# A change to a kernel

A Trainium2 kernel in raw Bass. Each change is traced through the code before it is run; then its result is given, and at the end why.

## The inputs

From the reference program:

~~~python
kernel_name = 'mk_prb_d1_jaxref_r8_b5fa3d'
~~~

The reference program's inputs, by name, type and shape:

~~~text
L0_attn_x: float32 [16, 256, 256]
L0_attn_gamma: float32 [256]
L0_attn_beta: float32 [256]
L0_attn_W1: float32 [128, 256]
L0_attn_b1: float32 [128]
L0_attn_W2: float32 [64, 128]
L0_attn_b2: float32 [64]
L0_attn_W3: float32 [1, 64]
L0_attn_b3: float32 [1]
L0_attn_Wqkv: float32 [192, 256]
L0_attn_bqkv: float32 [192]
L0_attn_Wout: float32 [256, 64]
L0_attn_bout: float32 [256]
L0_ffn_router: float32 [256, 8]
L0_ffn_w_up_gate: float32 [8, 256, 352]
L0_ffn_w_down: float32 [8, 176, 256]
L0_ffn_shared_w_up_gate: float32 [256, 1408]
L0_ffn_shared_w_down: float32 [704, 256]
~~~

## The kernel

This version passes the check below. Parts that the changes do not touch are left out, as marked.

~~~python
import concourse.bass as bass
from concourse import mybir
from contextlib import ExitStack
def lsn_attention_moe_block(
    nc: bass.Bass,
    x_d: bass.AP,
    gamma_d: bass.AP,
    beta_d: bass.AP,
    w1t_d: bass.AP,
    b1_d: bass.AP,
    w2t_d: bass.AP,
    b2_d: bass.AP,
    w3_d: bass.AP,
    b3_d: bass.AP,
    wqkvt_d: bass.AP,
    bqkv_d: bass.AP,
    woutt_d: bass.AP,
    bout_d: bass.AP,
    router_d: bass.AP,
    wug_d: bass.AP,
    wdn_d: bass.AP,
    swug_d: bass.AP,
    swdn_d: bass.AP,
    out_d: bass.AP,
):
# ... lines 26 to 31 left out
    ds = bass.ds
    P = 128
    NB, S, D = x_d.shape
    DC = D // P
    NT = NB * S // P
    HALVES = S // P
    F1, G2 = w2t_d.shape
    KD = woutt_d.shape[0]
    HEADS, HD = 32, KD // 32
    TOPK = max(1, int(S * 0.1))
    ROUNDS = (TOPK + 7) // 8
    EPS = 1e-5
    SCALE = float(HD) ** -0.5
    E = router_d.shape[1]
    TOKENS = NB * S
    CAP = -(-TOKENS * 2 * 5 // (E * 4))
    SLOTS = E * CAP
    I = wdn_d.shape[1]
# ... lines 50 to 52 left out
    JC = (J - TAIL) // P
# ... lines 54 to 64 left out
    CT = 4
# ... lines 66 to 72 left out
    kv_dram = nc.dram_tensor("kv_rows", (TOKENS, 2 * KD), f32, kind="Internal").ap()
    slot_dram = nc.dram_tensor("slot_inputs", (SLOTS, D), f32, kind="Internal").ap()
    xn_dram = nc.dram_tensor("xn_rows", (P, TOKENS // P, D), f32, kind="Internal").ap()
    yslot_dram = nc.dram_tensor("slot_outputs", (SLOTS, D), f32, kind="Internal").ap()
    ctx = ExitStack()
    with ctx:
        def sb(name, shape, dt=f32):
            return ctx.enter_context(nc.sbuf_tensor(name, shape, dt))
        def sem(name):
            return ctx.enter_context(nc.semaphore(name))
        xT1 = sb("xT1", [P, DC, TOKENS])
        qao = sb("qao", [P, NT, KD])
# ... lines 85 to 92 left out
        bout = sb("bout", [P, D])
# ... lines 94 to 99 left out
        slot_get = sb("slot_get", [P, NT, 2], u32)
        slot_put = sb("slot_put", [P, NT * 2], u32)
        ARENA = 39584
        arena = sb("arena", [P, ARENA])
        arena_at = nc.sbuf_base - 4 * ARENA
        taken = [0]
        def halves(name, n, *dims):
            pair = []
            for half in ("high", "low"):
                pair.append(nc.alloc_sbuf_tensor_at(f"{name}_{half}", [P, *dims], f32r, offset=arena_at + 4 * taken[0]))
                part(n)
            return pair
        def under(n, *dims):
            taken[0] -= n
            return part(n, *dims)
        def part(n, *dims):
            at = taken[0]
            taken[0] = at + n
            assert taken[0] <= ARENA
            view = arena[:, at:at + n]
            if len(dims) == 1:
                return view.rearrange("p (a b) -> p a b", a=dims[0])
            if len(dims) == 2:
                return view.rearrange("p (a b c) -> p a b c", a=dims[0], b=dims[1])
            return view
        h_both = part(2 * TOKENS, 2)
        hneg, hb = (h_both[:, k:k + 1, :].rearrange("p o n -> p (o n)") for k in range(2))
        rows_base = taken[0]
        r1 = part(R1 * STEP_ROWS * S, R1, STEP_ROWS)
        taken[0] += 4096
        attn_base = taken[0]
        kvg = part(2 * TOPK * 2 * KD, 2, TOPK)
        prod_at = taken[0]
        prod = part(TOPK * KD, TOPK)
        taken[0] = prod_at
        pve = part(TOPK * (KD + HEADS), TOPK)
        sc = part(TOPK * HEADS, TOPK)
        z1 = part(S)
        z_both = part(HALVES * S, HALVES)
        z0, z_late = (z_both[:, h:h + 1, :].rearrange("p o n -> p (o n)") for h in range(HALVES))
        h_now = [part(2 * S, 2), sb("h_now1", [P, 2, S])[:, :, :]]
        hneg_now, hb_now = ([h[:, k:k + 1, :].rearrange("p o n -> p (o n)") for h in h_now] for k in range(2))
        pair_end = taken[0]
        KEPT = ARENA - NT * D
        assert pair_end <= KEPT
        taken[0] = KEPT
        xn1 = part(NT * D, NT)
        taken[0] = KEPT
        r2 = part(R2 * 2 * 512, R2)
        top8 = sb("top8", [P, ROUNDS, 8])
        idx8 = sb("idx8", [P, ROUNDS, 8], u32)
        gidx = sb("gidx", [P, 2, ROUNDS * 8], u32)
        smax = sb("smax", [P, HEADS])
        srec = sb("srec", [P, HEADS])
        off_diag = sb("off_diag", [P, HALVES, S])
        taken[0] = rows_base + R1 * STEP_ROWS * S
        kvs = part(HALVES * 2 * KD, HALVES)
        zeros = part(SLOTS // P * D // NB)
        assert taken[0] <= attn_base
        taken[0] = attn_base
        w1t = part(DC * F1, DC)
        wqkvt = part(DC * 3 * KD, DC)
        bqkv = part(3 * KD)
        xn1s = part(HALVES * D, HALVES)
        xn2s = part(HALVES * D, HALVES)
        xT1s = part(DC * S, DC)
        xn2T = part(DC * S, DC)
        stats = part(2 * HALVES * 6, 2, HALVES)
        mv = part(2 * HALVES * 2, 2, HALVES)
        veps = part(2 * HALVES, 2)
# ... lines 170 to 175 stand in the diff
        besti = part(NT * E, NT).bitcast(u32)
        expert = part(NT * 2, NT)
        dlog = part(NT)
        edlog = part(NT)
        eden = part(NT)
        hot = [part(NT * E, NT) for _ in range(2)]
        hots = part(NT * E, NT)
        filled = part(NT * E, NT)
        base = part(NT * E, NT)
        hotpos = [part(NT * E, NT) for _ in range(2)]
        pos = part(NT * 2, NT)
        posc = part(NT * 2, NT)
        slotf = part(NT * 2, NT)
        over = part(NT * 2, NT)
        valid = part(NT * 2, NT)
        assert taken[0] <= attn_base + 2 * TOPK * 2 * KD
        taken[0] = 0
        xe = [part(2 * D, 2) for _ in range(XE)]
        wug_r, wdn_r, wug, wdn = [], [], [], []
        for i in range(2):
            wug_r.append(halves(f"wug{i}", DC * 2 * I, DC, 2 * I))
            wug.append(under(DC * 2 * I, DC))
            wdn_r.append(halves(f"wdn{i}", 2 * D, 2, D))
            wdn.append(under(2 * D, 2))
        assert taken[0] <= 2 * TOKENS
        xTe_r = [halves(f"xTe{i}", DC * 256, DC, 256) for i in range(AHEAD + 1)]
        sge = [part(2 * 256, 2) for _ in range(2)]
        hTe_r = [halves(f"hTe{i}", 2 * 256, 2, 256) for i in range(BEHIND)]
        oute = [part(2 * D, 2) for _ in range(2)]
        experts_end = taken[0]
        swdn_r = halves("swdn", (JC + 1) * D, JC + 1, D)
        swdn = under((JC + 1) * D, JC + 1)
        assert taken[0] <= attn_base
        taken[0] = KEPT
        swug_r = halves("swug", DC * 2 * J, DC, 2 * J)
        swug = under(DC * 2 * J, DC)
        xT_r = [halves("xT0", DC * 512, DC, 512)]
        taken[0] = 0
        resid = part(CT * D, CT)
        xnb = part(CT * D, CT)
        hTs_r = [halves(f"hTs{i}", 512, 512) for i in range(RING)]
        xT_r.append(halves("xT1", DC * 512, DC, 512))
        ys = [part(CT * 2 * D, CT, 2) for _ in range(2)]
        fin = [part(CT * D, CT) for _ in range(2)]
        assert taken[0] <= experts_end
        xstage = sb("xstage", [P, HALVES, D])
        istage = sb("istage", [P, HALVES * 2], u32)
        sgs = [xstage[:, :, :].rearrange("p h d -> p (h d)"), off_diag[:, :, :].rearrange("p h s -> p (h s)")]
        sge.append(xstage[:, :, :])
        ps = ctx.enter_context(nc.psum_tensor("ps", [P, 8, 512], f32))
        ps_t1 = ps[:, 0, :].rearrange("p (c s) -> p c s", c=DC)
        ps_t2 = ps[:, 1, :].rearrange("p (c s) -> p c s", c=DC)
        ps_h = ps[:, 2, 0:S]
        ps_qkv = ps[:, 3, :].rearrange("p (h n) -> p h n", h=HALVES)
        ps_logit = ps[:, 4, 0:HALVES * E].rearrange("p (h n) -> p h n", h=HALVES)
        ps_before = ps[:, 7, 0:NT * E].rearrange("p (t e) -> p t e", e=E)
        ps_count = ps[:, 7, NT * E:2 * NT * E].rearrange("p (t e) -> p t e", e=E)
        PS2 = 3
        def ps_l2(n):
            return ps[:, 2 * (n % PS2):2 * (n % PS2) + 2, :]
        ps_hneg = [ps[:, 7, i * S:(i + 1) * S] for i in range(2)]
        ps_sim = ps[:, 6, :].rearrange("p (h n) -> p h n", h=HALVES)
        def ps_xt(g):
            bank = (7, 4)[g] if g < 2 else 6 + g % 2
            return ps[:, bank, :].rearrange("p (c n) -> p c n", c=DC)
        def ps_gate(g):
            return ps[0:IM, 2 * (g % 2), 0:256]
        def ps_up(g):
            return ps[0:IM, 2 * (g % 2) + 1, 0:256]
        def ps_tail(g):
            return ps[:, 2 * (g % 2), 256:512]
        def ps_down(g):
            return ps[:, 4 + g % 2, :].rearrange("p (n d) -> p n d", n=2)
        first_loaded = sem("first_loaded")
        late_loaded = sem("late_loaded")
        x_loaded = sem("x_loaded")
        made = sem("made")
        ln_step = [sem(f"ln{r + 1}_step") for r in range(2)]
        rstd_ready = [sem(f"rstd{r + 1}_ready") for r in range(2)]
        logits_ready = sem("logits_ready")
        logits_saved = sem("logits_saved")
        t1_ready = sem("t1_ready")
        t2_ready = sem("t2_ready")
        xT1s_ready = sem("xT1s_ready")
        xn2T_ready = sem("xn2T_ready")
        h_ready = sem("h_ready")
        h_saved = sem("h_saved")
        qkv_ready = sem("qkv_ready")
# ... lines 264 to 269 stand in the diff
        hot_ready = sem("hot_ready")
        dlog_ready = sem("dlog_ready")
        exp_routed = sem("exp_routed")
        counts_ready = sem("counts_ready")
        route_done = sem("route_done")
        scattered = sem("scattered")
        r1_dve = sem("r1_dve")
        r1_act = sem("r1_act")
        l2_done = sem("l2_done")
        r2_done = sem("r2_done")
        l3_done = sem("l3_done")
        batch_copied = sem("batch_copied")
        batch_moved = sem("batch_moved")
        sim_taken = sem("sim_taken")
        topk_step = sem("topk_step")
        idx_ready = sem("idx_ready")
        gathered = [sem(f"gathered{h}") for h in range(HALVES)]
        attn_step = sem("attn_step")
        exp_ready = sem("exp_ready")
        xe_loaded = [sem(f"xe_loaded{i}") for i in range(XE)]
        wug_loaded = [sem(f"wug_loaded{i}") for i in range(2)]
        wdn_loaded = [sem(f"wdn_loaded{i}") for i in range(2)]
        xn_spilled = sem("xn_spilled")
        we_high = [sem(f"we_high{i}") for i in range(2)]
        we_low = [sem(f"we_low{i}") for i in range(2)]
        xt_done = sem("xt_done")
        xt_high = sem("xt_high")
        xt_low = sem("xt_low")
        gu_done = sem("gu_done")
        silu_done = sem("silu_done")
        mul_done = sem("mul_done")
        h_high = sem("h_high")
        h_low = sem("h_low")
        down_done = sem("down_done")
        down_copied = sem("down_copied")
        y_stored = [sem(f"y_stored{i}") for i in range(2)]
        pads_zeroed = sem("pads_zeroed")
        swug_loaded = sem("swug_loaded")
        swdn_loaded = sem("swdn_loaded")
        sgu_done = sem("sgu_done")
        ssilu_done = sem("ssilu_done")
        smul_done = sem("smul_done")
        shigh_done = sem("shigh_done")
        slow_done = sem("slow_done")
        shared_high = sem("shared_high")
        shared_split = sem("shared_split")
        xT_high = sem("xT_high")
        xT_low = sem("xT_low")
        aoT_high = sem("aoT_high")
        aoT_low = sem("aoT_low")
        aoT_done = sem("aoT_done")
        sdown_done = sem("sdown_done")
        ys_gathered = [[sem(f"ys_gathered{i}{half}") for half in ("front", "back")] for i in range(2)]
        resid_loaded = sem("resid_loaded")
        resid_ready = sem("resid_ready")
        prep_step = sem("prep_step")
        out_ready = sem("out_ready")
        down_taken = sem("down_taken")
        out_stored = [sem(f"out_stored{i}") for i in range(2)]
        START = 1
        started = [*ln_step, logits_ready, logits_saved, t1_ready, t2_ready, xT1s_ready, xn2T_ready, h_saved, qkv_ready, qkv_saved, kv_stored,
                   xT1_kept]
        FIRST_CONSTS, LATE_CONSTS = 16 * (5 + 2 * DC), 16 * 7
        LN = [3 * HALVES + 2, 3 * HALVES + 1]
        TS = 3 * ROUNDS - 1
        FOLDS = (12, 6, 3, 2, 1)
        SUBBED, PV_DONE = 4, 5
        AS = PV_DONE + len(FOLDS) + 2
        MADE = 11 + HALVES
# ... lines 339 to 344 stand in the diff
        GROUPS = BSTEPS // 2
        COPY, MOVE = 17, 20
        def dve_rows(s):
            return (6, 7, 6, 3, 3, 7, 5, 4, 5, 2, 7, 6, 2, 2, 3, 6)[s % STEPS]
        passed = {name: sem(f"{name}_passed") for name in ("dve", "pe", "pool")}
        def wait_alone(eng, name, what, value):
            eng.wait_ge(what, value)
            eng.sem_inc(passed[name], 1)
        UG_HIGH = {GPE * e - 3: e for e in range(1, E)}
        UG_LOW = {GPE * e - 2: e for e in range(1, E)}
        DN_HIGH = {GPE * e: e for e in range(1, E)}
        DN_LOW = {GPE * e + 1: e for e in range(1, E)}
        ALL = GB * (E // 2)
        EXP_AT = 0
        SWUG_HIGH, SWUG_LOW = {29: 0, 31: 1}, {32: 0, 34: 1}
        SWDN_HIGH, SWDN_LOW = 34, 37
        EXP_GROUP = {5: NT - 4, 23: NT - 3}
        TOKENS_HIGH, TOKENS_LOW = 36, 38
        EXP_SLOT = {10: NT - 2, 33: NT - 1}
        def expert_gate_up(i):
            return [(wug[i], *(h[:, :, :] for h in wug_r[i]))]
        def expert_down(i):
            return [(wdn[i][rows, m, :], *(h[rows, m, :] for h in wdn_r[i])) for m, rows in enumerate((slice(0, IM), slice(TAIL, 2 * TAIL)))]
        def expert_activations(g):
            return [(rows, sge[g % 3][rows, m, :], *(h[rows, m, :] for h in hTe_r[g % BEHIND]))
                    for m, rows in enumerate((slice(0, IM), slice(TAIL, 2 * TAIL)))]
        def slot_rows(m):
            return slice(0, P) if m < JC else slice(KD, KD + TAIL)
        def ps_heads():
            return ps[0:KD, 3, :]
        def ps_out(n, tiles=1):
            return ps[:, 4 + n:4 + n + tiles, 0:D]
        block = ctx.enter_context(nc.Block())
        @block.sync
        def _(sp):
            def load_x(b):
                sp.dma_start(xn1[:, ds(b * HALVES, HALVES), :], x_t[:, ds(b * HALVES, HALVES), :]).then_inc(x_loaded, 16)
            def load_const(dst, src, done):
                sp.dma_start(dst, src).then_inc(done, 16)
            load_x(0)
            for s in started:
                sp.sem_inc(s, START)
            load_const(router[:, :, :], router_d.rearrange("(c p) f -> p c f", p=P), first_loaded)
            load_const(w1t[:, :, :], w1t_d.rearrange("(c p) f -> p c f", p=P), first_loaded)
            for c in range(DC):
                load_const(gamma[:, c:c + 1], gamma_d[c * P:(c + 1) * P].rearrange("(p o) -> p o", o=1), first_loaded)
            for c in range(DC):
                load_const(beta[:, c:c + 1], beta_d[c * P:(c + 1) * P].rearrange("(p o) -> p o", o=1), first_loaded)
            sp.wait_ge(x_loaded, 16)
            load_x(1)
            load_const(wqkvt[:, :, :], wqkvt_d.rearrange("(c p) f -> p c f", p=P), first_loaded)
            load_const(b1[:, :], b1_d.rearrange("(p o) -> p o", o=1), first_loaded)
            load_const(bqkv[:, :], bqkv_d.partition_broadcast(P), first_loaded)
            load_const(w2t[:, :], w2t_d, late_loaded)
            sp.wait_ge(x_loaded, 32)
            load_x(2)
            load_const(b2[0:G2, :], b2_d.rearrange("(p o) -> p o", o=1), late_loaded)
            load_const(b2[G2:2 * G2, :], b2_d.rearrange("(p o) -> p o", o=1), late_loaded)
            load_const(b3[:, :], b3_d.partition_broadcast(P), late_loaded)
            load_const(bout[:, :], bout_d.partition_broadcast(P), late_loaded)
            sp.wait_ge(made, 1)
            load_const(w3win[0:G2, 32:33], w3_d.rearrange("o g -> g o"), late_loaded)
            load_const(w3win[G2:2 * G2, 33:34], w3_d.rearrange("o g -> g o"), late_loaded)
            LOADS = 4
            sp.wait_ge(x_loaded, 48)
            load_x(3)
            sp.wait_ge(made, 2)
            zv = slot_dram.rearrange("(k p n) d -> p k (n d)", k=NB, p=P)
            def store_batch(b):
                sp.dma_start(zv[:, ds(b, 1), :].rearrange("p k n -> p (k n)"), zeros).then_inc(slots_zeroed, 16)
                sp.wait_ge(ln_step[0], START + (b + 1) * LN[0])
                sp.dma_start(xn_dram[:, ds(b * HALVES, HALVES), :], xn1[:, ds(b * HALVES, HALVES), :]).then_inc(xn_spilled, 16)
                sp.wait_ge(qkv_saved, START + b * 2 + 2)
                sp.dma_start(kv_dram[ds(b * S, S), :].rearrange("(h p) n -> p h n", p=P), kvs)\
                  .then_inc(kv_stored, 16)
            with sp.Fori(0, NB - LOADS) as b:
                sp.wait_ge(x_loaded, b * 16 + 16 * LOADS)
                load_x(b + LOADS)
                store_batch(b)
            with sp.Fori(NB - LOADS, NB) as b:
# ... lines 425 to 437 stand in the diff
            def load_gate_up(e):
                sp.dma_start(wug[e % 2], wug_d[ds(e, 1), :, :].rearrange("o (c p) m -> p (o c) m", p=P)).then_inc(wug_loaded[e % 2], 16)
            def load_down(e):
                raw = wdn[e % 2]
                sp.dma_start(raw[0:IM, 0, :], wdn_d[ds(e, 1), 0:IM, :].rearrange("o p d -> p (o d)"))\
                  .then_inc(wdn_loaded[e % 2], 16)
                sp.dma_start(raw[TAIL:2 * TAIL, 1, :], wdn_d[ds(e, 1), IM:I, :].rearrange("o p d -> p (o d)"))\
                  .then_inc(wdn_loaded[e % 2], 16)
            def load_slots(g):
                sp.dma_start(xe[g % XE], expert_rows(slot_dram, g)).then_inc(xe_loaded[g % XE], 16)
            def store_group(g):
                sp.wait_ge(down_copied, g + 1)
                sp.dma_start(expert_rows(yslot_dram, g), oute[g % 2]).then_inc(y_stored[g % 2], 16)
            for e in range(2):
                load_gate_up(e)
                load_down(e)
            sp.wait_ge(scattered, 16 * 2 * NT)
            for g in range(XE):
                load_slots(g)
            SPLIT = 4
            SWUG_LOAD = 5
            SWDN_LOAD = SWUG_LOAD + 2 * DC * SPLIT
            WIDTH = 2 * J // SPLIT
            def load_shared_gate_up(c, j):
                sp.dma_start(swug[:, c, j * WIDTH:(j + 1) * WIDTH], swug_d[c * P:(c + 1) * P, j * WIDTH:(j + 1) * WIDTH])\
                  .then_inc(swug_loaded, 16)
            def load_shared_down(m):
                if m < JC:
                    sp.dma_start(swdn[:, m, :], swdn_d[m * P:(m + 1) * P, :]).then_inc(swdn_loaded, 16)
                else:
                    sp.dma_start(swdn[0:KD, JC, :], woutt_d).then_inc(swdn_loaded, 16)
                    sp.dma_start(swdn[KD:KD + TAIL, JC, :], swdn_d[JC * P:J, :]).then_inc(swdn_loaded, 16)
            for g in range(ALL):
                if g + XE < ALL:
                    sp.wait_ge(xt_done, g + 1)
                    load_slots(g + XE)
                if g >= BEHIND:
                    store_group(g - BEHIND)
                if g == SWUG_LOAD:
                    sp.wait_ge(l3_done, NB * GROUPS)
                if SWUG_LOAD <= g < SWDN_LOAD and (g - SWUG_LOAD) % 2 == 0:
                    load_shared_gate_up(*divmod((g - SWUG_LOAD) // 2, SPLIT))
                if SWDN_LOAD <= g <= SWDN_LOAD + JC:
                    load_shared_down(g - SWDN_LOAD)
                if g % GPE == GPE - 1 and g // GPE + 2 < E:
                    sp.wait_ge(gu_done, g + 1)
                    load_gate_up(g // GPE + 2)
                if g % GPE == BEHIND - 1 and 0 < g // GPE < E - 1:
                    sp.wait_ge(down_done, g - BEHIND + 1)
                    load_down(g // GPE + 1)
            def load_resid(c):
                if c:
                    sp.wait_ge(resid_ready, 2 * c - 1)
                sp.dma_start(resid, x_t[:, c * CT:(c + 1) * CT, :]).then_inc(resid_loaded, 16)
                sp.dma_start(xnb, xn_dram[:, c * CT:(c + 1) * CT, :]).then_inc(resid_loaded, 16)
            def store_output(c, b):
                if c < NCH - 1:
                    sp.wait_ge(prep_step, c * PREP + (b + 1) * CT)
                else:
                    sp.wait_ge(out_ready, b + 1)
                sp.dma_start(out_t[:, c * CT + 2 * b:c * CT + 2 * b + 2, :], fin[c % 2][:, 2 * b:2 * b + 2, :]).then_inc(out_stored[c % 2], 16)
            sp.wait_ge(xt_done, ALL)
            load_resid(0)
            for g in range(ALL - BEHIND, ALL):
                store_group(g)
            for c in range(NCH):
                if c + 1 < NCH:
                    load_resid(c + 1)
                for b in range(2):
                    store_output(c, b)
            for i in range(2):
                sp.wait_ge(out_stored[i], 32 * (NCH // 2))
        @block.gpsimd
        def _(pool):
            nc.gpsimd.memset(w3win[:, :], 0.0).then_inc(made, 1)
            nc.gpsimd.memset(zeros, 0.0).then_inc(made, 1)
            nc.gpsimd.memset(ident[:, :], 0.0).then_inc(made, 1)
            nc.gpsimd.memset(earlier[:, :], 1.0).then_inc(made, 1)
            nc.gpsimd.memset(ones[:, :], 1.0).then_inc(made, 1)
            nc.gpsimd.memset(neg_half, -0.5).then_inc(made, 1)
            nc.gpsimd.memset(off_diag[:, :, :], 1.0).then_inc(made, 1)
            pool.wait_ge(made, 7)
            nc.gpsimd.affine_select(out=ident[:, :], in_=ident[:, :], compare_op=ALU.not_equal, fill=1.0, base=0,
                                    pattern=[[-1, P]], channel_multiplier=1).then_inc(made, 1)
            nc.gpsimd.affine_select(out=earlier[:, :], in_=earlier[:, :], compare_op=ALU.is_gt, fill=0.0, base=0,
                                    pattern=[[1, P]], channel_multiplier=-1).then_inc(made, 1)
            nc.gpsimd.iota(iota8[:, :], pattern=[[1, E]], base=0, channel_multiplier=0,
                           allow_small_or_imprecise_dtypes=True).then_inc(made, 1)
            nc.gpsimd.iota(batch_row[:, :], pattern=[[S, NB]], base=0, channel_multiplier=0,
                           allow_small_or_imprecise_dtypes=True).then_inc(made, 1)
            for h in range(HALVES):
                nc.gpsimd.affine_select(out=off_diag[:, h, :], in_=off_diag[:, h, :], compare_op=ALU.not_equal, fill=0.0,
                                        base=P * h, pattern=[[-1, S]], channel_multiplier=1).then_inc(made, 1)
            def inverse_root(b, r):
                pool.wait_ge(ln_step[r], START + b * LN[r] + (2 * HALVES + 1))
                nc.gpsimd.tensor_tensor(rstd[:, r, :], veps[:, r, :], neg_half, ALU.pow).then_inc(rstd_ready[r], 1)
            inverse_root(0, 0)
            with pool.Fori(0, NB - 1) as b:
                inverse_root(b + 1, 0)
                inverse_root(b, 1)
            inverse_root(NB - 1, 1)
            pool.wait_ge(kv_stored, START + 16 * NB)
            pool.wait_ge(slots_zeroed, 16 * NB)
# ... lines 541 to 555 stand in the diff
                    held[what.name] = count
                    wait_alone(pool, "pool", what, count)
            def gather_turn(t, r):
                if t == NT - 4:
                    return l2_done, NB * BSTEPS - BSTEPS + GATHER_AT + r * (BSTEPS - GATHER_AT) // TOPK
                if t == NT - 1 and r >= IN_GROUPS:
                    return sgu_done, 1 + (r - IN_GROUPS) // 2
                return gu_done, GATHER_GROUP[t] + r * 5 // 8
            def gather_tile(b, h, first, paced, rows=range(TOPK)):
                t = b * HALVES + h
                wait_alone(pool, "pool", idx_ready, t + 1)
                if not first:
                    wait_alone(pool, "pool", attn_step, (t - 2) * AS + PV_DONE)
# ... lines 569 to 574 stand in the diff
                        out=kvg[:, h, r, :], out_offset=None, in_=kv_dram,
                        in_offset=bass.IndirectOffsetOnAxis(ap=gidx[:, h, r:r + 1], axis=0)).then_inc(gathered[h], 16)
            def split_expert(parts, loaded, count, done):
                pool.wait_ge(loaded, count)
                for i, (raw, high, low) in enumerate(parts):
                    nc.gpsimd.tensor_copy(high, raw).then_inc(we_high[0], 1)
                    wait_alone(pool, "pool", we_high[0], done + (i + 1))
                    nc.gpsimd.tensor_tensor(low, raw, high.bitcast(f32), ALU.subtract).then_inc(we_low[0], 1)
                    wait_alone(pool, "pool", we_low[0], done + (i + 1))
            def zero_pads():
                pool.wait_ge(l2_done, NB * BSTEPS)
                for high, low in (*wdn_r, *hTe_r):
                    nc.gpsimd.memset(high[0:TAIL, 1, :].bitcast(f32), 0.0).then_inc(pads_zeroed, 1)
                    nc.gpsimd.memset(low[0:TAIL, 1, :].bitcast(f32), 0.0).then_inc(pads_zeroed, 1)
            def add_residual(c):
                pool.wait_ge(resid_loaded, (c + 1) * 32)
                if c >= 2:
                    pool.wait_ge(out_stored[c % 2], c // 2 * 32)
                nc.gpsimd.tensor_tensor(fin[c % 2], resid, xnb, ALU.add).then_inc(resid_ready, 1)
                pool.wait_ge(resid_ready, 2 * c + 1)
                nc.gpsimd.tensor_tensor(fin[c % 2], fin[c % 2], bout[:, :].unsqueeze(1).to_broadcast([P, CT, D]), ALU.add)\
# ... lines 596 to 615 stand in the diff
            split_expert(expert_down(0), wdn_loaded[0], 32, 1)
            zero_pads()
            gather_tile(NB - 2, 1, False, 0)
            gather_tile(NB - 1, 0, False, 0)
            gather_tile(NB - 1, 1, False, 0, range(IN_GROUPS + 7))
            add_residual(0)
            gather_tile(NB - 1, 1, False, 0, range(IN_GROUPS + 7, TOPK))
            def output_turn(c, i):
                if c == 0:
                    return 4 + i * 3 // 4
                return (10, 15, 20, 25, 30, 36, 42)[c - 1] + i * 5 // 8
            def gather_outputs(c):
                if c == 0:
                    pool.wait_ge(down_done, ALL)
                    pool.wait_ge(y_stored[0], 16 * ALL // 2)
                    pool.wait_ge(y_stored[1], 16 * ALL // 2)
                if c >= 2:
                    pool.wait_ge(prep_step, (c - 1) * PREP)
                for n in range(CT):
                    for k in range(2):
                        hold(sgu_done, output_turn(c, 2 * n + k))
                        pool.indirect_dma_start(
                            out=ys[c % 2][:, n, k, :], out_offset=None, in_=yslot_dram,
                            in_offset=bass.IndirectOffsetOnAxis(ap=slot_get[:, c * CT + n, k:k + 1], axis=0))\
                            .then_inc(ys_gathered[c % 2][n // 2], 16)
            for c in range(NCH):
                if c:
                    add_residual(c)
                gather_outputs(c)
        @block.tensor
        def _(pe):
            pe.wait_ge(made, MADE)
            def transpose_first(b):
                pe.wait_ge(ln_step[0], START + b * LN[0] + (LN[0] - 1))
                pe.wait_ge(xT1_kept, START + b)
                for h in range(HALVES):
                    for c in range(DC):
                        last = nc.tensor.transpose(ps_t1[:, c, h * P:(h + 1) * P], xn1s[:, h, c * P:(c + 1) * P], ident[:, :])
                last.then_inc(t1_ready, 1)
            def router_logits(b):
                pe.wait_ge(xT1s_ready, START + b + 1)
                pe.wait_ge(logits_saved, START + b)
                for h in range(HALVES):
                    for c in range(DC):
                        last = nc.tensor.matmul(ps_logit[:, h, :], xT1s[:, c, h * P:(h + 1) * P], router[:, c, :],
                                                start=(c == 0), stop=(c == DC - 1))
                last.then_inc(logits_ready, 1)
            def transpose_second(b):
                pe.wait_ge(ln_step[1], START + b * LN[1] + LN[1])
                pe.wait_ge(xn2T_ready, START + b * DC)
                for h in range(HALVES):
                    for c in range(DC):
                        last = nc.tensor.transpose(ps_t2[:, c, h * P:(h + 1) * P], xn2s[:, h, c * P:(c + 1) * P], ident[:, :])
                last.then_inc(t2_ready, 1)
            def project(b):
                pe.wait_ge(xn2T_ready, START + b * DC + DC)
                pe.wait_ge(h_saved, START + b * 2)
                for c in range(DC):
                    last = nc.tensor.matmul(ps_h, w1t[:, c, :], xn2T[:, c, :], start=(c == 0), stop=(c == DC - 1))
                last.then_inc(h_ready, 1)
                pe.wait_ge(qkv_saved, START + b * 2)
                for h in range(HALVES):
                    for c in range(DC):
                        last = nc.tensor.matmul(ps_qkv[:, h, 0:3 * KD], xn2T[:, c, h * P:(h + 1) * P], wqkvt[:, c, :],
                                                start=(c == 0), stop=(c == DC - 1))
                last.then_inc(qkv_ready, 1)
            transpose_first(0)
            pe.wait_ge(first_loaded, FIRST_CONSTS)
            router_logits(0)
            with pe.Fori(0, NB - 1) as b:
                transpose_first(b + 1)
# ... lines 687 to 761 left out
            def down(g):
# ... lines 763 to 770 left out
                for n in range(2):
                    for m, rows in enumerate((slice(0, IM), slice(0, P))):
                        last = products(ps_down(g)[:, n, :], [h[rows, m, n * P:(n + 1) * P] for h in hTe_r[g % BEHIND]],
                                        [h[rows, m, :] for h in wdn_r[i % 2]], m == 0, m == 1)
# ... lines 775 to 834 left out
        def _(act):
            act.wait_ge(made, 5)
            nc.scalar.activation(smax[:, 0:1], ones[:, 0:1], ACT.Copy)
            def keep_first(b):
                act.wait_ge(ln_step[0], START + b * LN[0] + (LN[0] - 1))
                nc.scalar.activation(xn1[:, ds(b * HALVES, HALVES), :], xn1s, ACT.Copy).then_inc(ln_step[0], 1)
# ... lines 841 to 843 left out
                nc.scalar.activation(xT1[:, :, ds(b * S, S)], ps_t1, ACT.Copy).then_inc(xT1_kept, 1)
# ... lines 845 to 857 left out
            def keep_second(b, ahead=0):
# ... lines 859 to 866 left out
                nc.scalar.activation(hneg[:, ds(b * S, S)], ps_h, ACT.Copy, scale=-1.0).then_inc(h_saved, 1)
                nc.scalar.activation(hb[:, ds(b * S, S)], ps_h, ACT.Identity, bias=b1[:, 0:1]).then_inc(h_saved, 1)
            keep_first(0)
            act.wait_ge(first_loaded, FIRST_CONSTS)
            with act.Fori(0, NB - 1) as b:
# ... lines 872 to 892 left out
            def exp_scores(t):
                act.wait_ge(attn_step, t * AS + SUBBED)
                nc.scalar.activation(pve[:, :, KD:KD + HEADS], sc, ACT.Exp, scale=SCALE).then_inc(exp_ready, 1)
# ... lines 896 to 949 left out
            def activations_high(g):
                act.wait_ge(mul_done, g + 1)
                for rows, h, high, low in expert_activations(g):
# ... lines 953 to 976 left out
            def slot_silu(q):
                m = q % SM
                rows = slot_rows(m)
# ... lines 980 to 984 left out
                nc.scalar.activation(sgs[q % 2][rows], ps[:, 2 * (q % 2), :] if m < JC else ps[0:TAIL, 2, :], ACT.Silu).then_inc(ssilu_done, 1)
            def slot_high(q):
                rows = slot_rows(q % SM)
                act.wait_ge(smul_done, q + 1)
                nc.scalar.activation(hTs_r[q % RING][0][rows, :], sgs[q % 2][rows], ACT.Copy).then_inc(shigh_done, 1)
            def heads_high(c):
                act.wait_ge(aoT_done, c + 1)
                nc.scalar.activation(hTs_r[(c * SM + JC) % RING][0][0:KD, :], ps_heads(), ACT.Copy).then_inc(aoT_high, 1)
# ... lines 993 to 1009 left out
        def _(dve):
            def tokens(b, h):
                return xn1[:, ds(b * HALVES + h, 1), :].rearrange("p o d -> p (o d)")
# ... lines 1013 to 1032 left out
            def save_logits(b):
                dve.wait_ge(logits_ready, START + b + 1)
                nc.vector.tensor_copy(logits[:, ds(b * HALVES, HALVES), :], ps_logit).then_inc(logits_saved, 1)
            def save_projections(b):
                dve.wait_ge(qkv_ready, START + b + 1)
                nc.vector.tensor_tensor(qao[:, ds(b * HALVES, HALVES), :], ps_qkv[:, :, 0:KD],
                                        bqkv[:, 0:KD].unsqueeze(1).to_broadcast([P, HALVES, KD]), ALU.add).then_inc(qkv_saved, 1)
                dve.wait_ge(kv_stored, START + b * 16)
                nc.vector.tensor_tensor(kvs, ps_qkv[:, :, KD:3 * KD],
                                        bqkv[:, KD:3 * KD].unsqueeze(1).to_broadcast([P, HALVES, 2 * KD]), ALU.add)\
                    .then_inc(qkv_saved, 1)
            def copy_batch(b, i):
                nc.vector.tensor_copy(h_now[i], h_both[:, :, ds(b * S, S)]).then_inc(batch_copied, 1)
# ... lines 1046 to 1071 left out
            with dve.Fori(1, NB - 1) as b:
# ... lines 1073 to 1086 left out
            def route(s):
# ... lines 1088 to 1123 left out
                if s == 15:
                    link(nc.vector.tensor_scalar(posc, pos, float(CAP - 1), None, ALU.min))
                    link(nc.vector.tensor_scalar(valid, pos, float(CAP), None, ALU.is_lt))
                    link(nc.vector.tensor_scalar(over, pos, float(CAP), float(2 * SLOTS), ALU.is_ge, ALU.mult))
                    link(nc.vector.scalar_tensor_tensor(slotf, expert, float(CAP), posc, ALU.mult, ALU.add))
                    link(nc.vector.tensor_copy(slot_get[:, :, :], slotf))
                    link(nc.vector.tensor_tensor(slot_put[:, :].rearrange("p (t k) -> p t k", k=2), slotf, over, ALU.add))
# ... lines 1131 to 1154 left out
            def topk_rows(t, h, b):
                dve.wait_ge(topk_step, t * TS + TS)
                nc.vector.tensor_scalar(gidx[:, h, :], idx8[:, :, :].rearrange("p r k -> p (r k)"), batch_row[:, ds(b, 1)], None, ALU.add)\
                    .then_inc(idx_ready, 1)
            def weigh(t, h, n, first=False):
                if not first:
                    dve.wait_ge(attn_step, t * AS)
                dve.wait_ge(gathered[h], n * (16 * TOPK))
                nc.vector.tensor_tensor(prod, kvg[:, h, :, 0:KD], qao[:, ds(t, 1), :].to_broadcast([P, TOPK, KD]), ALU.mult)\
# ... lines 1164 to 1172 left out
            def less_max(t):
                dve.wait_ge(attn_step, t * AS + 3)
                nc.vector.tensor_tensor(sc, sc, smax[:, :].unsqueeze(1).to_broadcast([P, TOPK, HEADS]), ALU.subtract)\
                    .then_inc(attn_step, 1)
            def times_values(t, h):
                dve.wait_ge(exp_ready, t + 1)
                nc.vector.tensor_tensor(pve[:, :, 0:KD].rearrange("p r (h d) -> p r h d", d=2),
                                        kvg[:, h, :, KD:2 * KD].rearrange("p r (h d) -> p r h d", d=2),
                                        pve[:, :, KD:KD + HEADS].unsqueeze(3).to_broadcast([P, TOPK, HEADS, 2]), ALU.mult)\
                    .then_inc(attn_step, 1)
            def fold(t, i):
                n = FOLDS[i]
                rows = TOPK - sum(FOLDS[:i])
                dve.wait_ge(attn_step, t * AS + (PV_DONE + i))
                nc.vector.tensor_tensor(pve[:, 0:n, :], pve[:, 0:n, :], pve[:, rows - n:rows, :], ALU.add).then_inc(attn_step, 1)
            def invert(t):
                dve.wait_ge(attn_step, t * AS + (AS - 2))
                nc.vector.reciprocal(srec[:, :], pve[:, 0, KD:KD + HEADS]).then_inc(attn_step, 1)
            def scale(t):
                dve.wait_ge(attn_step, t * AS + (AS - 1))
                nc.vector.tensor_tensor(qao[:, ds(t, 1), :].rearrange("p o (h d) -> p (o h) d", d=2),
                                        pve[:, 0, 0:KD].rearrange("p (h d) -> p h d", d=2),
                                        srec[:, :].unsqueeze(2).to_broadcast([P, HEADS, 2]), ALU.mult).then_inc(attn_step, 1)
# ... lines 1196 to 1267 left out
            def gate_times_up(g):
                dve.wait_ge(silu_done, g + 1)
                for (rows, h, high, low), up in zip(expert_activations(g), (ps_up(g), ps_tail(g)[TAIL:2 * TAIL])):
                    last = nc.vector.tensor_tensor(h, h, up, ALU.mult)
                last.then_inc(mul_done, 1)
            def activations_low(g):
                dve.wait_ge(h_high, g + 1)
                for rows, h, high, low in expert_activations(g):
# ... lines 1276 to 1286 left out
            ATTENTION_SLOT = {q: (t, i) for t, slots in ((NT - 2, (0, 1, 6, 7, 12, 13, 18, 19)), (NT - 1, (24, 25, 30, 31, 36, 37, 42, 43)))
                              for i, q in enumerate(slots)}
# ... lines 1289 to 1339 left out
            def slot_times_up(q):
                m = q % SM
                rows, bank = slot_rows(m), 2 * (q % 2) + 1 if m < JC else 2
                dve.wait_ge(ssilu_done, q + 1)
                nc.vector.tensor_tensor(sgs[q % 2][rows], sgs[q % 2][rows], ps[rows, bank, :], ALU.mult).then_inc(smul_done, 1)
            def slot_low(q):
                rows = slot_rows(q % SM)
                high, low = hTs_r[q % RING]
                dve.wait_ge(shigh_done, q + 1)
                nc.vector.tensor_tensor(low[rows, :], sgs[q % 2][rows], high[rows, :].bitcast(f32), ALU.subtract).then_inc(slow_done, 1)
            def heads_low(c):
                high, low = hTs_r[(c * SM + JC) % RING]
                dve.wait_ge(aoT_high, c + 1)
                nc.vector.tensor_tensor(low[0:KD, :], ps_heads(), high[0:KD, :].bitcast(f32), ALU.subtract).then_inc(aoT_low, 1)
# ... lines 1354 to 1403 left out
def kernel(**inputs):
# ... lines 1405 to 1410 left out
    for name, transposed in _INS:
# ... lines 1412 to 1414 left out
        elif name.endswith("up_gate"):
            g = a.reshape(a.shape[:-1] + (2, a.shape[-1] // 2))
            main, tail = g[..., :-64], g[..., -64:]
            a = _np.concatenate([p.reshape(a.shape[:-1] + (-1,)) for p in (main, tail)], axis=-1)
        a = _np.ascontiguousarray(a)
        arrays[f"in_{name}_dram"] = a
        args.append(nc.dram_tensor(f"in_{name}_dram", a.shape, _mybir.dt.from_np(a.dtype), kind="ExternalInput").ap())
    for i, (shape, dtype) in enumerate(_OUTS):
        dt = _mybir.dt.from_np(_np.dtype(dtype))
        args.append(nc.dram_tensor(f"out_{i}_dram", shape, dt, kind="ExternalOutput").ap())
# ... lines 1425 to 1428 left out
~~~

## The check

Each version is built for the chip and then run in the instruction-level simulator with its race detector on. The run must end, and the outputs must be finite and agree with the reference within bounds. A version can fail by a data race, a semaphore race, a deadlock, NaN or inf, wrong values, a read of memory that it has not written, or a refusal by the build. The simulator fills memory that was never written with NaN and refuses most reads of bytes that still belong to an earlier tile. The race detector takes semaphore waits and drains, with what follows from them, as order. Queue order serves between TensorE's matmuls and transposes, except in the row-tile case below; on another engine it does not order a compute instruction's write after an earlier compute instruction's read, whatever the distance. It also counts as data races, when nothing orders them, two engines on one PSUM bank and 32-partition quadrant, reads included; two matmuls from different row tiles of one tiling mode into one bank and quadrant; and two Pool instructions in which different Q7 cores both read or both write the same 16 partitions, the cores being counted from each operand's start partition. A wait on an engine's compute instruction covers its earlier compute instructions. Most reads of SBUF or PSUM bytes last written under another tensor's name are refused, padding included.

## Change 1, to the kernel above

~~~diff
--- before.py
+++ after.py
@@ -170,6 +170,14 @@
         rstd = part(2 * HALVES, 2)
         neg_half = part(HALVES)
         assert taken[0] <= attn_base + TOPK * 2 * KD
+        FIRST_PUT = 9
+        early_rows = []
+        taken[0] = attn_base
+        for i in range(FIRST_PUT):
+            if i == TOPK * 2 * KD // (HALVES * D):
+                taken[0] = prod_at
+            early_rows.append(part(HALVES * D, HALVES))
+        assert taken[0] <= prod_at + TOPK * (KD + 2 * HEADS)
         taken[0] = attn_base + TOPK * 2 * KD
         logits = part(NT * E, NT)
         best = part(NT * E, NT)
@@ -264,6 +272,7 @@
         qkv_saved = sem("qkv_saved")
         kv_stored = sem("kv_stored")
         staged = sem("staged")
+        early_staged = [sem(f"early_staged{i}") for i in range(FIRST_PUT)]
         xT1_kept = sem("xT1_kept")
         slots_zeroed = sem("slots_zeroed")
         route_step = sem("route_step")
@@ -339,6 +348,7 @@
         ROWS_AHEAD = 2
         LAG = 3
         GATHER_AT = 9
+        IN_A_ROW = 6
         PREP = 2 * CT
         SM = JC + 1
         SLOTS_S = NCH * SM
@@ -425,13 +435,15 @@
                 store_batch(b)
             sp.wait_ge(route_done, 1)
             sp.wait_ge(xn_spilled, 16 * NB)
-            def stage(b):
-                sp.dma_start(xstage[:, :, :], xn_dram[:, ds(b * HALVES, HALVES), :]).then_inc(staged, 16)
-                sp.dma_start(istage[:, :], slot_put[:, ds(b * (HALVES * 2), HALVES * 2)]).then_inc(staged, 16)
+            for i in range(FIRST_PUT):
+                sp.dma_start(early_rows[i], xn_dram[:, i * HALVES:(i + 1) * HALVES, :]).then_inc(early_staged[i], 16)
+            def stage(i):
+                sp.dma_start(xstage[:, 0, :], xn_dram[:, ds(i + FIRST_PUT * HALVES, 1), :].rearrange("p o d -> p (o d)")).then_inc(staged, 16)
+                sp.dma_start(istage[:, 0:2], slot_put[:, ds((i + FIRST_PUT * HALVES) * 2, 2)]).then_inc(staged, 16)
             stage(0)
-            with sp.Fori(1, NB) as b:
-                sp.wait_ge(scattered, b * (16 * 2 * HALVES))
-                stage(b)
+            with sp.Fori(1, NT - FIRST_PUT * HALVES) as i:
+                sp.wait_ge(scattered, i * 32 + 16 * 2 * HALVES * FIRST_PUT)
+                stage(i)
             sp.wait_ge(batch_copied, NB)
             def expert_rows(dram, g):
                 return dram[ds(g // GPE * CAP, CAP), :].rearrange("(p n) d -> p n d", p=P)[:, 2 * (g % GPE):2 * (g % GPE) + 2, :]
@@ -541,15 +553,22 @@
             def pace(b, op):
                 if op % EVERY == 0:
                     wait_alone(pool, "pool", l2_done, b * BSTEPS + (BSTEPS + GATHER_AT + op * BSTEPS // ROW))
-            def scatter_batch(b, before=None):
-                wait_alone(pool, "pool", staged, b * 32 + 32)
+            def put(rows, slots):
+                pool.indirect_dma_start(out=slot_dram, out_offset=bass.IndirectOffsetOnAxis(ap=slots, axis=0), in_=rows, in_offset=None,
+                                        bounds_check=SLOTS - 1, oob_is_err=False).then_inc(scattered, 16)
+            def scatter_early(i):
+                wait_alone(pool, "pool", early_staged[i], 16)
                 for h in range(HALVES):
                     for k in range(2):
-                        if before is not None:
-                            pace(before, TOPK + 2 * h + k)
-                        pool.indirect_dma_start(
-                            out=slot_dram, out_offset=bass.IndirectOffsetOnAxis(ap=istage[:, 2 * h + k:2 * h + k + 1], axis=0),
-                            in_=xstage[:, h, :], in_offset=None, bounds_check=SLOTS - 1, oob_is_err=False).then_inc(scattered, 16)
+                        n = (i * HALVES + h) * 2 + k
+                        if n and n % IN_A_ROW == 0:
+                            wait_alone(pool, "pool", scattered, 16 * n)
+                        put(early_rows[i][:, h, :], slot_put[:, n:n + 1])
+            def scatter_tile(b):
+                wait_alone(pool, "pool", staged, b * 32 + 32)
+                for k in range(2):
+                    pace(b, TOPK + k)
+                    put(xstage[:, 0, :], istage[:, k:k + 1])
             held = {}
             def hold(what, count):
                 if count > held.get(what.name, 0):
@@ -569,6 +588,8 @@
                 for r in rows:
                     if r and r < paced:
                         pace(b, h * (ROW - TOPK) + r)
+                        if r % IN_A_ROW == 0:
+                            wait_alone(pool, "pool", gathered[h], b * (16 * TOPK) + 16 * r)
                     if r >= paced and t >= NT - 4:
                         hold(*gather_turn(t, r))
                     pool.indirect_dma_start(
@@ -596,20 +617,18 @@
                     .then_inc(resid_ready, 1)
             GATHER_GROUP = {NT - 3: 0, NT - 2: 16, NT - 1: 32}
             IN_GROUPS = 13
-            EARLY = 5
             EVERY = 1
-            ROW = HALVES * TOPK + 4
-            for b in range(EARLY):
-                scatter_batch(b)
-            for h in range(HALVES):
-                gather_tile(0, h, True, TOPK)
-            with pool.Fori(1, NB - EARLY + 1) as b:
+            ROW = HALVES * TOPK + 2
+            for i in range(FIRST_PUT):
+                scatter_early(i)
+            wait_alone(pool, "pool", scattered, 16 * 2 * HALVES * FIRST_PUT)
+            gather_tile(0, 0, True, TOPK)
+            scatter_tile(0)
+            gather_tile(0, 1, True, TOPK)
+            with pool.Fori(1, NB - 2) as b:
                 gather_tile(b, 0, False, TOPK)
-                scatter_batch(b + (EARLY - 1), b)
+                scatter_tile(b)
                 gather_tile(b, 1, False, TOPK)
-            with pool.Fori(NB - EARLY + 1, NB - 2) as b:
-                for h in range(HALVES):
-                    gather_tile(b, h, False, TOPK)
             gather_tile(NB - 2, 0, False, 0)
             wait_alone(pool, "pool", gathered[0], (NB - 1) * (16 * TOPK))
             split_expert(expert_gate_up(0), wug_loaded[0], 16, 0)
~~~

### Trace

1. The diff, hunk by hunk.
- Arena layout: `FIRST_PUT = 9` and nine `early_rows` views from `attn_base`, jumping to `prod_at` at one index.
- Nine new semaphores `early_staged[i]`.
- `IN_A_ROW = 6`.
- SP: nine early loads from `xn_dram`; `stage` now moves one tile into `xstage[:, 0, :]` and two columns into `istage`; new waits on `scattered`.
- Pool: `put`, `scatter_early`, `scatter_tile` replace `scatter_batch`.
- `gather_tile`: every sixth paced gather waits on `gathered[h]`.
- Pool main sequence: `EARLY` goes, `ROW` loses 2, two loops become one.

2. Constants. `FOLDS` sums to 24 and folds 25 rows to 1, so TOPK is 25, S 256, HALVES 2, ROUNDS 4. A 512-column bank viewed as (DC, S) gives DC 2, D 256. HD is 2 (`d=2`), so KD is 64. `output_turn` covers eight chunks of CT 4, so NT is 32 and NB 16. `ps_l2` holds two banks, 1024 words; with rows stacked in two halves of 256 columns, that fits 8 rows a step and BSTEPS 32 (`COPY, MOVE = 17, 20` fits inside 32). BSTEPS itself is in a part not shown.

3. Early row addresses. A row is 512 words. 25·128 // 512 = 6, so rows 0..5 lie at `attn_base` + 0..3072, inside kvg half 0 (3200 words). Rows 6..8 lie at `prod_at` + 0..1536. The assert bound is `prod_at` + 25·128 = +3200, met. `z1` starts at +3200, so z and `h_now` are untouched. No sbuf growth. `taken[0]` is then set back to `attn_base + TOPK * 2 * KD`, as the logits need.

4. Are the bytes under rows 0..5 free when SP loads them? They belonged to `w1t`, `wqkvt`, `bqkv`, `xn1s`, `xn2s`, `xT1s`, `xn2T` and the LN statistics. SP has waited `qkv_saved, START + b * 2 + 2` at b = 15: both DVE reads of `bqkv` are done, and behind them `qkv_ready`, hence the PE reads of `w1t`, `xn2T`, `wqkvt` and the transposes of `xn1s`, `xn2s`. `ln_step[0]` at START + 16·LN[0] covers ACT's copy out of `xn1s` in `keep_first(15)`. `xT1s` is read by `router_logits(15)`, which `save_logits` waits for, and SP's wait on `route_done` covers DVE's earlier work. Pool's read of `neg_half` in `inverse_root(15, 1)` raises `rstd_ready[1]`, which the second normalization must consume before `transpose_second(15)` can be fed; the consuming line is in an omitted part, but qkv_saved depends on that data. Routing temporaries start at +3200, above 3072. Closed.

5. Rows 6..8 at `prod_at`: who uses that area earlier? Routing asserts its end at or below `attn_base + 2 * TOPK * 2 * KD`, which is `prod_at`. `xn1` starts at KEPT, at or above `pair_end`. So only `prod` and `pve` share the bytes of rows 6..8. The first write is `weigh(0, ...)` behind `gathered[h]`, and the gathers are issued after `wait_alone(pool, "pool", scattered, 16 * 2 * HALVES * FIRST_PUT)` = 576. That is all 36 early scatters, so their reads are finished. The same wait guards the gathers' own write over rows 0..5. Closed by that line.

6. Early data. `early_rows[i]` is [P, 2, 256] and the source `xn_dram[:, 2i:2i+2, :]` has the same shape. `xn_spilled` ≥ 256 orders the DRAM read after all 16 spills. Each load has its own semaphore with one increment of 16, so `early_staged[i]` ≥ 16 is full completion, as the Trainium skill on DMA asks (one semaphore per in-flight slot).

7. Early scatter indices. n = (2i + h)·2 + k: i = 0 gives 0..3; i = 4 gives 16..19; i = 8 gives 32..35. `slot_put` is laid out "p (t k)" with k = 2, so column n is tile 2i+h, choice k. Pool reads `slot_put` directly instead of through `istage`. Is it ordered after DVE's write? `early_staged[0]` belongs to a DMA that SP issued after `route_done`, the same event that guarded the old copy of `slot_put`. Closed.

8. Waits on `scattered` in the early part: at n = 6, 12, 18, 24, 30 the value is 16·n, exactly all scatters issued. No later increment can stand in for an earlier one. At most six are in flight, against four before; they write distinct slots, since overflowing ones get 2·SLOTS added and are dropped by `bounds_check`. `slots_zeroed` is waited for before. Closed.

9. Staged tiles. SP: `stage(0)` then i = 1..13 (NT − 18 = 14). Pool: `scatter_tile(0)` and b = 1..13 from `Fori(1, NB - 2)`. Both 14. Stage i reads tile i + 18 and columns (i + 18)·2, +2: i = 0 gives tile 18, columns 36..37; i = 7 gives tile 25, columns 50..51; i = 13 gives tile 31, columns 62..63, the end of the 64. Before stage i, SP waits 576 + 32i: 608 at i = 1 is the early 36 plus tile 0's two, so `xstage` and `istage` are free. Pool waits `staged` ≥ 32b + 32, the full sum issued so far. Total 576 + 14·32 = 1024 = 16·2·NT, what `load_slots` waits for. Shapes: `xstage[:, 0, :]` and the rearranged source are both [P, 256].

10. Later users of `xstage`: `sge[2]` and `sgs[0]` are filled by expert and shared silu; group 2 needs its slots, loaded only after `scattered` ≥ 1024. Shared slots 0 onward follow the experts. `istage` has no other user printed. Closed.

11. Gather throttle. At r = 6, 12, 18, 24 the wait is b·400 + 16r on `gathered[h]`. Tiles 0..b−1 of that half gave 400 each, this tile has issued r. For b = 0, r = 6: 96. For b = 13, r = 24: 5584. Exact sums, DMA completions only, no dependence on another engine. DVE's wait n·400 is unaffected.

12. Could the new pacing deadlock with DVE? `pace` waits on l2_done at b·B + B + 9 + op·B//ROW. With B = 32: half 0's last op 24 gives 24·32//52 = 14, formerly 24·32//54 = 14. Half 1's last op is 27 + 24 = 51: 31, formerly 53·32//54 = 31. The scatter ops 25, 26 give 15, 16; formerly 25..28 gave 14..16. So the latest point at which a tile's gathers end does not move. For b = 0 the scatter now stands between the two gathers, at step 57, before the end of half 1 at 72. DVE's attention placement is omitted, and if B were larger, half 0 would shift by a few steps; that stays a residual risk.

13. SP now stays in the staging loop longer. Its last wait, 576 + 416 = 992, is met after `scatter_tile(12)`, paced in batch 13, before `batch_copied` reaches 16. The last scatter, b = 13, is paced to l2_done 14·32 + 9 + 16 = 473 of 512. Neither l2 nor attention needs SP's work after the loop in that interval. `wug_loaded[0]`, needed by `split_expert`, follows. After the loop `gathered[0]` ≥ 15·400 agrees with batches 0..14. Closed.

14. Operands: indirect DMAs stay on Pool, plain loads on SP, with no cast. Nine semaphores are added to roughly a hundred, under the 256 on the core, of which some are reserved.

15. Weighing: no fault found. The riskiest new access is the early rows' overlay of kvg half 0 and `prod`, closed by the wait for `scattered` 576 before `gather_tile(0, 0, True, TOPK)`. What remains is the omitted DVE schedule against the slightly changed pacing. The forecast is a pass.

Verdict before the run: it passes the check (chance of passing: 87 in 100).

### Result

The version passed the check. It also gave the right result on a Trainium2 chip.

## Why change 1 passed

A near version failed with a semaphore race:

~~~text
SemaphoreRace: Pool (I-585) waits for semaphore $119 staged >= 16, which can be met by SP (I-234) (incremented it to 16) and also by SP (I-240) (incremented it to 112): on hardware the wait may pass after either.
~~~

From that version to this one:

~~~diff
--- before.py
+++ after.py
@@ -273,4 +273,5 @@
         kv_stored = sem("kv_stored")
         staged = sem("staged")
+        early_staged = [sem(f"early_staged{i}") for i in range(FIRST_PUT)]
         xT1_kept = sem("xT1_kept")
         slots_zeroed = sem("slots_zeroed")
@@ -436,5 +437,5 @@
             sp.wait_ge(xn_spilled, 16 * NB)
             for i in range(FIRST_PUT):
-                sp.dma_start(early_rows[i], xn_dram[:, i * HALVES:(i + 1) * HALVES, :]).then_inc(staged, 16)
+                sp.dma_start(early_rows[i], xn_dram[:, i * HALVES:(i + 1) * HALVES, :]).then_inc(early_staged[i], 16)
             def stage(i):
                 sp.dma_start(xstage[:, 0, :], xn_dram[:, ds(i + FIRST_PUT * HALVES, 1), :].rearrange("p o d -> p (o d)")).then_inc(staged, 16)
@@ -557,5 +558,5 @@
                                         bounds_check=SLOTS - 1, oob_is_err=False).then_inc(scattered, 16)
             def scatter_early(i):
-                wait_alone(pool, "pool", staged, 16 * i + 16)
+                wait_alone(pool, "pool", early_staged[i], 16)
                 for h in range(HALVES):
                     for k in range(2):
@@ -565,5 +566,5 @@
                         put(early_rows[i][:, h, :], slot_put[:, n:n + 1])
             def scatter_tile(b):
-                wait_alone(pool, "pool", staged, b * 32 + (16 * FIRST_PUT + 32))
+                wait_alone(pool, "pool", staged, b * 32 + 32)
                 for k in range(2):
                     pace(b, TOPK + k)
~~~

The easiest place to break was the order between nine early loads in flight and the Pool scatters that read them. Each load now raises its own `early_staged[i]` once by 16, and `wait_alone(pool, "pool", early_staged[i], 16)` can be met by that load alone.

The near version put all nine on `staged` and waited for `16 * i + 16`. SP issues them with no wait between. The message names the wait `staged >= 16` and two increments that can meet it: I-234, to 16, and I-240, to 112. As 112 is 7·16, these are likely the loads for i = 0 and i = 6. The two transfers of `stage(0)` also raised `staged` without a wait. The rule comes from the message, and the Trainium skill on DMA agrees: a shared semaphore can fill from a later DMA's engines, so each slot in flight needs its own when it is waited for before the others.

With `staged` left to the tile stages, `b * 32 + 32` is the full sum issued, because SP waits on `scattered` before each next stage.

The overlay holds too: `wait_alone(pool, "pool", scattered, 16 * 2 * HALVES * FIRST_PUT)`, 576, ends the scatters' reads before gathers overwrite rows 0 to 5 and before `prod` reuses rows 6 to 8.

The trace in hindsight. The forecast was right. Step 6 decided it: one semaphore with one increment of 16 per load. Steps 5, 8 and 9 close the reuse of the rows and the `scattered` and `staged` sums; 576 + 14·32 = 1024 recounts.

Step 2 guessed 32 for BSTEPS, and steps 12 and 13 compute with it. Step 12 also left DVE's omitted attention placement open. Step 4 relied on an omitted line that consumes `rstd_ready[1]`. The pass settles the pacing doubt for the simulated run, and the separate chip run gave the right result; neither confirms the guessed value.

To carry over. When a change puts several DMA loads in flight where one was staged at a time, check that each wait has a semaphore that no load outside its count can raise, unless that load's increment is ordered after the wait or after the increments that the wait counted.
